# A change to a kernel

A Trainium2 kernel in Tile for eight cores. Each change is traced through the code before it is run; then its result is given, and at the end why.

## The inputs

From the reference program:

~~~python
kernel_name = 'mk_perceiver_d1_seqx_r4_56fbec'
~~~

The reference program's inputs, by name, type and shape, before any split over the cores:

~~~text
x: bfloat16 [128, 32, 256]
ctx_1024: bfloat16 [128, 257, 256]
L0_xattn_Wq: bfloat16 [256, 256]
L0_xattn_bq: bfloat16 [256]
L0_xattn_Wk: bfloat16 [256, 256]
L0_xattn_bk: bfloat16 [256]
L0_xattn_Wv: bfloat16 [256, 256]
L0_xattn_bv: bfloat16 [256]
L0_xattn_Wo: bfloat16 [256, 256]
L0_xattn_bo: bfloat16 [256]
L0_attn_in_w: bfloat16 [512, 256]
L0_attn_in_b: bfloat16 [512]
L0_attn_conv_w: bfloat16 [512, 1, 3]
L0_attn_conv_b: bfloat16 [512]
L0_attn_x_proj_w: bfloat16 [80, 512]
L0_attn_x_proj_b: bfloat16 [80]
L0_attn_dt_w: bfloat16 [512, 64]
L0_attn_dt_b: bfloat16 [512]
L0_attn_A_log: bfloat16 [512, 16]
L0_attn_D_param: bfloat16 [512]
L0_attn_out_w: bfloat16 [256, 512]
L0_attn_out_b: bfloat16 [256]
L0_ffn_w_gate: bfloat16 [1024, 256]
L0_ffn_w_up: bfloat16 [1024, 256]
L0_ffn_w_down: bfloat16 [256, 1024]
~~~

## The kernel

This version passes the check below.

~~~python
import concourse.bass as bass
from concourse import mybir
_BF = mybir.dt.bfloat16
_F16 = mybir.dt.float16
_F32 = mybir.dt.float32
_A = mybir.AluOpType
_F = mybir.ActivationFunctionType
_X = mybir.AxisListType.X
def input_shard_spec():
    ax = ("core_a", "core_b", "hbm")
    return {"x": (ax, None, None), "ctx_1024": (ax, None, None)}
def kernel(tc, ins, outs):
    nc = tc.nc
    x, ctx, out = ins["x"], ins["ctx_1024"], outs[0]
    V, S, G, T, D = nc.vector, nc.scalar, nc.gpsimd, nc.tensor, nc.sync
    NB, L, C = 16, 32, 256
    NT = 4
    with (
        tc.sbuf_pool(name="cst", bufs=1) as cp,
        tc.sbuf_pool(name="wk", bufs=2) as wp,
        tc.psum_pool(name="ps", bufs=2) as pp,
        tc.tile_pool(name="dr", bufs=1, space=bass.MemoryType.DRAM) as dp,
    ):
        pA_cm = tc.sbuf_pool(name="pA", bufs=1)
        pA = pA_cm.__enter__()
        def sa(shape, dt, name):
            return pA.tile(shape, dt, name=name)
        def sb(shape, dt, name):
            return cp.tile(shape, dt, name=name)
        def pbank(name="mm", bufs=5):
            return pp.tile([128, 512], _F32, name=name, tag=name, bufs=bufs)
        def ptr(name="tp", dt=_BF, bufs=3):
            return pp.tile([128, 1024], dt, name=name, tag="tp", bufs=bufs)
        def ldw(eng, name, key, pat, shape, mk=sa, **kw):
            t = mk(shape, _BF, name)
            eng.dma_start(out=t[:], in_=ins[key].rearrange(pat, **kw))
            return t
        ms = tc.manual_schedule()
        ms.__enter__()
        x_sb = sa([128, NT, C], _BF, "x_sb")
        xv = x.rearrange("b (t l) c -> l b t c", t=NT)
        for l in range(8):
            (S if l in (0, 3, 6) else D if l in (1, 4, 7) else G).dma_start(out=x_sb[l * 16:(l + 1) * 16, :, :], in_=xv[l])
        ident = sb([128, 128], _BF, "ident")
        G.memset(ident[:], 1.0)
        G.affine_select(out=ident[:], in_=ident[:], pattern=[[-1, 128]], compare_op=_A.is_equal,
                        fill=0.0, base=0, channel_multiplier=1)
        half = sb([128, 4], _F32, "half")
        G.memset(half[:], -0.5)
        wq = ldw(S, "wq", "L0_xattn_Wq", "(k p) c -> p k c", [128, 2, C], p=128)
        wk = ldw(S, "wkk", "L0_xattn_Wk", "(k p) c -> p k c", [128, 2, C], p=128)
        ctx_sb = sa([128, NB, 2, C], _BF, "ctx_sb")
        for g in range(4):
            D.dma_start(out=ctx_sb[:, g * 4:(g + 1) * 4],
                        in_=ctx[g * 4:(g + 1) * 4, 0:256, :].rearrange("b (p j) c -> p b j c", j=2))
        ctl = sa([16, C], _BF, "ctl")
        sm = sb([128, 104], _BF, "sm")
        with nc.allow_non_contiguous_dma(reason="small bias columns"):
            G.dma_start(out=sm[:, 92:94], in_=ins["L0_xattn_bq"].rearrange("(k p) -> p k", p=128))
        G.dma_start(out=ctl[:], in_=ctx[:, 256, :])
        G.dma_start(out=sm[:, 0:64], in_=ins["L0_attn_A_log"].rearrange("(p k) n -> p (k n)", k=4))
        G.dma_start(out=sm[:, 64:76], in_=ins["L0_attn_conv_w"].rearrange("(p k) o w -> p (k o w)", k=4))
        wo = ldw(D, "wo", "L0_xattn_Wo", "(k p) c -> p k c", [128, 2, C], p=128)
        wv = ldw(D, "wv", "L0_xattn_Wv", "(k p) c -> p k c", [128, 2, C], p=128)
        inw = ldw(D, "inw", "L0_attn_in_w", "(p k) c -> p k c", [128, 4, C], k=4)
        xpw = ldw(D, "xpw", "L0_attn_x_proj_w", "a b -> a b", [80, 512])
        dtw = ldw(D, "dtw", "L0_attn_dt_w", "(p k) c -> p k c", [128, 4, 64], k=4)
        outw = ldw(D, "outw", "L0_attn_out_w", "(k p) d -> p k d", [128, 2, 512], p=128)
        wg = ldw(D, "wg", "L0_ffn_w_gate", "(p k) c -> p k c", [128, 8, C], mk=sb, k=8)
        wu = ldw(D, "wu", "L0_ffn_w_up", "(p k) c -> p k c", [128, 8, C], mk=sb, k=8)
        wd = ldw(D, "wd", "L0_ffn_w_down", "(k p) i -> p k i", [128, 2, 1024], mk=sb, p=128)
        def ln_bn(src):
            st = wp.tile([128, 6], _F32, name="st", tag="st", bufs=4)
            V.bn_stats(st[:], src)
            return st
        def ln_stats(src, k, mvt):
            V.bn_aggr(mvt[:, k, :], ln_bn(src)[:])
        def ln_rstd(mvt, rs, a, b):
            V.tensor_scalar(rs[:, a:b], mvt[:, a:b, 1], 1e-5, None, _A.add)
            G.tensor_tensor(rs[:, a:b], rs[:, a:b], half[:, a:b], _A.pow)
        xnT = sa([128, 2, 512], _BF, "xnT")
        mva = sa([128, NT, 2], _F32, "mva")
        rsa = sa([128, NT], _F32, "rsa")
        ctl128 = sa([128, C], _BF, "ctl128")
        V.memset(ctl128[:], 0.0)
        sts = [ln_bn(x_sb[:, t, :]) for t in range(NT)]
        for t in range(NT):
            V.bn_aggr(mva[:, t, :], sts[t][:])
        ln_rstd(mva, rsa, 0, NT)
        q = G
        q.dma_start(out=sm[:, 76:80], in_=ins["L0_attn_in_b"].rearrange("(p k) -> p k", k=4))
        q.dma_start(out=sm[:, 80:84], in_=ins["L0_attn_conv_b"].rearrange("(p k) -> p k", k=4))
        q.dma_start(out=sm[:, 84:88], in_=ins["L0_attn_dt_b"].rearrange("(p k) -> p k", k=4))
        q.dma_start(out=sm[:, 88:92], in_=ins["L0_attn_D_param"].rearrange("(p k) -> p k", k=4))
        with nc.allow_non_contiguous_dma(reason="small bias columns"):
            q.dma_start(out=sm[:, 94:96], in_=ins["L0_xattn_bv"].rearrange("(k p) -> p k", p=128))
            q.dma_start(out=sm[0:80, 96:97], in_=ins["L0_attn_x_proj_b"].rearrange("(p o) -> p o", o=1))
        ctlb = sa([128, 4, C], _BF, "ctlb")
        for b in range(4):
            G.dma_start(out=ctlb[b * 32:(b + 1) * 32, :, :],
                        in_=ctx.rearrange("(g b) s c -> b s g c", b=4)[b, 256:257].broadcast_to([32, 4, C]))
        bob = sa([128, C], _BF, "bob")
        q.dma_start(out=bob[:], in_=ins["L0_xattn_bo"].rearrange("(o c) -> o c", o=1).broadcast_to([128, C]))
        oub = sb([128, C], _BF, "oub")
        q.dma_start(out=oub[:], in_=ins["L0_attn_out_b"].rearrange("(o c) -> o c", o=1).broadcast_to([128, C]))
        identh = sb([128, 128], _F16, "identh")
        G.tensor_copy(identh[:], ident[:])
        onesf = sb([128, 128], _F32, "onesf")
        G.memset(onesf[:], 1.0)
        hp = sa([128, 4, 34 * 16], _BF, "hp")
        for h in range(4):
            G.memset(hp[:, h, 0:16], 0.0)
            G.memset(hp[:, h, 33 * 16:34 * 16], 0.0)
        dtT = sb([80, 4, 128], _BF, "dtT")
        G.memset(dtT[:], 0.0)
        neg192 = sb([128, 1], _F32, "neg192")
        G.memset(neg192[:], -192.0)
        neg1536 = sb([128, 1], _F32, "neg1536")
        G.memset(neg1536[:], -1536.0)
        def w4(dst, pt):
            return dst
        m1 = sa([128, 2, C], _BF, "m1")
        ps = pbank()
        for k in range(2):
            for o in range(2):
                T.matmul(ps[:, k * 256:(k + 1) * 256], wq[:, o, k * 128:(k + 1) * 128], wk[:, o, :],
                         start=(o == 0), stop=(o == 1))
        S.activation(m1[:].rearrange("p k c -> p (k c)"), ps[:], _F.Copy, scale=1.0 / 16.0)
        ctT = sa([128, 2, NB, 258], _BF, "ctT")
        def ctx_tr(b2, eng):
            pt = ptr()
            ptv = pt[:].rearrange("p (k b j t) -> p k b j t", k=2, b=2, j=2)
            for k in range(2):
                for b in range(2):
                    for j in range(2):
                        T.transpose(ptv[:, k, b, j, :], ctx_sb[:, b2 * 2 + b, j, k * 128:(k + 1) * 128], ident[:])
            pt4 = pt[:].rearrange("p (k b s) -> p k b s", k=2, b=2)
            if eng is V:
                V.tensor_copy(ctT[:, :, b2 * 2:b2 * 2 + 2, 0:256], pt4)
            else:
                S.activation(ctT[:, :, b2 * 2:b2 * 2 + 2, 0:256], pt4, _F.Copy)
        ctx_tr(0, S)
        ctx_tr(1, S)
        pt = ptr()
        ptv = pt[:].rearrange("p (k t) -> p k t", k=2)
        for t in range(NT):
            xn = pA.tile([128, C], _BF, name="xn", tag="xn", bufs=4)
            V.tensor_scalar(xn[:], x_sb[:, t, :], mva[:, t, 0:1], rsa[:, t:t + 1], _A.subtract, _A.mult)
            for k in range(2):
                T.transpose(ptv[:, k, t * 128:(t + 1) * 128], xn[:, k * 128:(k + 1) * 128], ident[:])
        V.tensor_copy(xnT[:, 0, :], pt[:, 0:512])
        S.activation(xnT[:, 1, :], pt[:, 512:1024], _F.Copy)
        qb = sb([128, 2], _F32, "qb")
        ps = pbank()
        for k in range(2):
            for o in range(2):
                T.matmul(ps[:, k:k + 1], wk[:, o, k * 128:(k + 1) * 128], sm[:, 92 + o:93 + o],
                         start=(o == 0), stop=(o == 1))
        V.tensor_scalar(qb[:], ps[:, 0:2], 1.0 / 16.0, None, _A.mult)
        ctx_tr(2, V)
        qT = sa([128, 2, 512], _BF, "qT")
        for k in range(2):
            ps = pbank()
            for c in range(2):
                T.matmul(ps[:], m1[:, c, k * 128:(k + 1) * 128], xnT[:, c, :], start=(c == 0), stop=(c == 1))
            if k == 0:
                S.activation(qT[:, k, :], ps[:], _F.Identity, bias=qb[:, k:k + 1])
            else:
                V.tensor_scalar(qT[:, k, :], ps[:], qb[:, k:k + 1], None, _A.add)
        ctx_tr(3, S)
        V.tensor_copy(ctl128[0:16, :], ctl[:])
        pt = ptr()
        for k in range(2):
            T.transpose(pt[:, k * 128:(k + 1) * 128], ctl128[:, k * 128:(k + 1) * 128], ident[:])
        for k in range(2):
            V.tensor_copy(ctT[:, k, :, 256], pt[:, k * 128:k * 128 + 16])
        sf = sb([128, 104], _F32, "sf")
        V.tensor_copy(sf[:, 0:96], sm[:, 0:96])
        V.tensor_copy(sf[0:80, 96:97], sm[0:80, 96:97])
        negA = sb([128, 64], _F32, "negA")
        S.activation(negA[:], sf[:, 0:64], _F.Exp)
        G.tensor_scalar(negA[:], negA[:], -1.0, 0.0, _A.mult, _A.add)
        xb = sa([128, NT, C], _F32, "xb")
        for t in range(NT):
            G.tensor_tensor(xb[:, t, :], x_sb[:, t, :], bob[:], _A.add)
        diag = sb([128, 12, 128], _BF, "diag")
        diagA = sb([128, 64, 128], _BF, "diagA")
        for k in range(4):
            for w in range(3):
                G.tensor_scalar(diag[:, k * 3 + w, :], ident[:], sf[:, 64 + k * 3 + w:65 + k * 3 + w], 1.0, _A.mult, _A.mult)
        attT = sa([128, 2, 512], _BF, "attT")
        P, sr, PT, at, lt = [], [], [], [], []
        for g in range(4):
            ps = pbank()
            for b in range(4):
                for k in range(2):
                    T.matmul(ps[b * 32:(b + 1) * 32, 0:257],
                             qT[:, k, :].rearrange("p (l b) -> p b l", b=16)[:, g * 4 + b, :],
                             ctT[:, k, g * 4 + b, 0:257], start=(k == 0), stop=(k == 1),
                             tile_position=(0, b * 32))
            if g < 2:
                ctx_tr(g * 2 + 4, V)
                ctx_tr(g * 2 + 5, S)
            nm = sa([128, 1], _F32, "nm%d" % g)
            V.tensor_reduce(nm[:], ps[:, 0:257], _X, _A.max, negate=True)
            P.append(sa([128, 258], _BF, "P%d" % g))
            sr.append(sa([128, 2], _F32, "sr%d" % g))
            S.activation(P[g][:, 0:257], ps[:, 0:257], _F.Exp, bias=nm[:], accum_out=sr[g][:, 0:1])
        woT = sa([128, 2, C], _BF, "woT")
        wovT = sa([128, 2, C], _BF, "wovT")
        bvb = sa([128, 2, 128], _BF, "bvb")
        def pt_stage(g):
            pt = ptr()
            for j in range(2):
                T.transpose(pt[:, j * 128:(j + 1) * 128], P[g][:, j * 128:(j + 1) * 128], ident[:])
            PT.append(pA.tile([128, 2, 128], _BF, name="PT", tag="PT", bufs=4))
            V.tensor_copy(PT[g][:].rearrange("p j t -> p (j t)"), pt[:, 0:256])
            V.tensor_copy(sr[g][:, 1:2], P[g][:, 256:257])
            V.reciprocal(sr[g][:, 0:1], sr[g][:, 0:1])
            V.tensor_tensor(sr[g][:, 1:2], sr[g][:, 1:2], sr[g][:, 0:1], _A.mult)
            lt.append(pA.tile([128, C], _BF, name="lt", tag="lt", bufs=4))
            G.tensor_scalar(lt[g][:], ctlb[:, g, :], sr[g][:, 1:2], 1.0, _A.mult, _A.mult)
        def av_stage(g):
            ps2 = pbank()
            for b in range(4):
                for j in range(2):
                    T.matmul(ps2[b * 32:(b + 1) * 32, 0:256], PT[g][:, j, b * 32:(b + 1) * 32],
                             ctx_sb[:, g * 4 + b, j, :], start=(j == 0), stop=(j == 1),
                             tile_position=(0, b * 32))
            at.append(pA.tile([128, C], _BF, name="at", tag="at", bufs=4))
            V.scalar_tensor_tensor(at[g][:], ps2[:, 0:256], sr[g][:, 0:1], lt[g][:], _A.mult, _A.add)
        def at_stage(g):
            pt = ptr()
            for k in range(2):
                T.transpose(pt[:, k * 128:(k + 1) * 128], at[g][:, k * 128:(k + 1) * 128], ident[:])
            S.activation(attT[:].rearrange("p k (l b) -> p k b l", b=16)[:, :, g * 4:(g + 1) * 4, :],
                         pt[:, 0:256].rearrange("p (k b l) -> p k b l", k=2, b=4), _F.Copy)
        pt_stage(0)
        pt_stage(1)
        pt_stage(2)
        av_stage(0)
        pt_stage(3)
        av_stage(1)
        at_stage(0)
        av_stage(2)
        at_stage(1)
        av_stage(3)
        pt = ptr()
        for m in range(2):
            for o in range(2):
                T.transpose(pt[:, m * 256 + o * 128:m * 256 + (o + 1) * 128], wo[:, o, m * 128:(m + 1) * 128], ident[:])
        S.activation(woT[:].rearrange("p k c -> p (k c)"), pt[:, 0:512], _F.Copy)
        for m in range(2):
            V.tensor_copy(bvb[:, m, :], sm[:, 94 + m:95 + m].broadcast_to([128, 128]))
        at_stage(2)
        at_stage(3)
        ps = pbank()
        for c in range(2):
            for m in range(2):
                T.matmul(ps[:, c * 256:(c + 1) * 256], wv[:, m, c * 128:(c + 1) * 128], woT[:, m, :],
                         start=(m == 0), stop=(m == 1))
        S.activation(wovT[:].rearrange("p k c -> p (k c)"), ps[:], _F.Copy)
        def mkdiagA(a, b, eng):
            for k in range(a, b):
                if eng is S:
                    S.activation(diagA[:, k, :], ident[:], _F.Copy, scale=negA[:, k:k + 1])
                else:
                    eng.tensor_scalar(diagA[:, k, :], ident[:], negA[:, k:k + 1], 1.0, _A.mult, _A.mult)
        x1 = sb([128, NT, C], _F32, "x1")
        xn1T = sa([128, 2, 512], _BF, "xn1T")
        mvb = sa([128, NT, 2], _F32, "mvb")
        rsb = sa([128, NT], _F32, "rsb")
        for t in range(NT):
            ps = pbank()
            tl = slice(t * 128, (t + 1) * 128)
            for k in range(2):
                T.matmul(ps[:, 0:256], xnT[:, k, tl], woT[:, k, :], start=(k == 0), stop=False)
            for k in range(2):
                T.matmul(ps[:, 0:256], bvb[:, k, :], woT[:, k, :], start=False, stop=False)
            for k in range(2):
                T.matmul(ps[:, 0:256], attT[:, k, tl], wovT[:, k, :], start=False, stop=(k == 1))
            V.tensor_tensor(x1[:, t, :], ps[:, 0:256], xb[:, t, :], _A.add)
            if t:
                sts[t - 1] = ln_bn(x1[:, t - 1, :])
            if t > 1:
                V.bn_aggr(mvb[:, t - 2, :], sts[t - 2][:])
            if t == 3:
                ln_rstd(mvb, rsb, 0, 2)
        sts[3] = ln_bn(x1[:, 3, :])
        V.bn_aggr(mvb[:, 2, :], sts[2][:])
        V.bn_aggr(mvb[:, 3, :], sts[3][:])
        ln_rstd(mvb, rsb, 2, 4)
        inwT = sa([128, 2, 4, 128], _BF, "inwT")
        pt = ptr()
        ptv = pt[:].rearrange("p (k h d) -> p k h d", k=2, h=4)
        for k in range(2):
            for h in range(4):
                T.transpose(ptv[:, k, h, :], inw[:, h, k * 128:(k + 1) * 128], ident[:])
        S.activation(inwT[:].rearrange("p k h d -> p (k h d)"), pt[:], _F.Copy)
        mkdiagA(16, 48, G)
        asum = sb([128, 8], _F32, "asum")
        ws = sb([128, 8], _F32, "ws")
        wgT = sb([128, 2, 1024], _BF, "wgT")
        wuT = sb([128, 2, 1024], _BF, "wuT")
        wdT = sb([128, 8, C], _BF, "wdT")
        owT = sb([128, 4, C], _BF, "owT")
        def q_abs(i):
            jnk = wp.tile([128, 1024], _BF, name="jnk", tag="gs")
            wf = (wg, wu, wd)[i][:].rearrange("p k c -> p (k c)")
            for k in range(2):
                S.activation(jnk[:], wf[:, k * 1024:(k + 1) * 1024], _F.Abs, accum_out=asum[:, k * 3 + i:k * 3 + i + 1])
        def q_scale():
            ps = pbank()
            for k in range(2):
                T.matmul(ps[:, 0:3], onesf[:], asum[:, k * 3:k * 3 + 3], start=(k == 0), stop=(k == 1))
            V.tensor_scalar(ws[:, 0:3], ps[:, 0:3], 1.0 / 262144.0, 1e-5, _A.mult, _A.max)
            V.reciprocal(ws[:, 3:6], ws[:, 0:3])
            V.tensor_scalar(ws[:, 0:3], ws[:, 0:3], 1.0 / 127.0, None, _A.mult)
        def q_round(i, eng):
            tb = (wg, wu, wd)[i][:].rearrange("p k c -> p (k c)")
            eng.tensor_scalar(tb, tb, ws[:, 3 + i:4 + i], 192.0, _A.mult, _A.add)
            V.tensor_scalar(tb, tb, 193.0, 191.0, _A.min, _A.max)
        def q_tr(i, c, eng):
            tb = (wg, wu, wd)[i][:].rearrange("p k c -> p (k c)")
            pt = ptr()
            if i < 2:
                dst = (wgT, wuT)[i][:, c, :]
                for k in range(8):
                    T.transpose(pt[:, k * 128:(k + 1) * 128], tb[:, k * 256 + c * 128:k * 256 + (c + 1) * 128], ident[:])
            else:
                tbv = tb.rearrange("p (o i k) -> p o k i", o=2, k=8)
                dst = wdT[:, c * 4:(c + 1) * 4, :].rearrange("p k c -> p (k c)")
                for k in range(4):
                    for o in range(2):
                        T.transpose(pt[:, k * 256 + o * 128:k * 256 + (o + 1) * 128], tbv[:, o, c * 4 + k, :], ident[:])
            if eng is V:
                V.tensor_scalar(dst, pt[:], -192.0, None, _A.add)
            else:
                S.activation(dst, pt[:], _F.Identity, bias=neg192[:])
        for i in range(3):
            q_abs(i)
        xpT = sb([128, 4, 80], _BF, "xpT")
        pt = ptr()
        for h in range(4):
            T.transpose(pt[:, h * 128:h * 128 + 80],
                        xpw[:].rearrange("a (p k) -> a k p", k=4)[:, h, :], ident[0:80, 0:80])
        V.tensor_copy(xpT[:], pt[:, 0:512].rearrange("p (h a) -> p h a", h=4)[:, :, 0:80])
        pt = ptr()
        for h in range(4):
            T.transpose(pt[0:64, h * 128:(h + 1) * 128], dtw[:, h, :], ident[:])
        V.tensor_copy(dtT[0:64].rearrange("p h d -> p (h d)"), pt[0:64, 0:512])
        pt = ptr()
        for h in range(4):
            for o in range(2):
                T.transpose(pt[:, h * 256 + o * 128:h * 256 + (o + 1) * 128],
                            outw[:, o, :].rearrange("a (p k) -> a k p", k=4)[:, h, :], ident[:])
        S.activation(owT[:].rearrange("p h c -> p (h c)"), pt[:], _F.Copy)
        pt1 = ptr()
        ptv = pt1[:].rearrange("p (k t) -> p k t", k=2)
        for t in range(NT):
            xn = pA.tile([128, C], _BF, name="xn1", tag="xn", bufs=4)
            V.tensor_scalar(xn[:], x1[:, t, :], mvb[:, t, 0:1], rsb[:, t:t + 1], _A.subtract, _A.mult)
            for k in range(2):
                T.transpose(ptv[:, k, t * 128:(t + 1) * 128], xn[:, k * 128:(k + 1) * 128], ident[:])
        V.tensor_copy(xn1T[:, 0, :], pt1[:, 0:512])
        S.activation(xn1T[:, 1, :], pt1[:, 512:1024], _F.Copy)
        uT = sb([128, 4, 512], _BF, "uT")
        def inproj(h):
            ps = pbank()
            for k in range(2):
                T.matmul(ps[:], inwT[:, k, h, :], xn1T[:, k, :], start=(k == 0), stop=(k == 1))
            if h % 2:
                V.tensor_scalar(hp[:, h, 16:16 + 512], ps[:], sf[:, 76 + h:77 + h], None, _A.add)
            else:
                S.activation(hp[:, h, 16:16 + 512], ps[:], _F.Identity, bias=sf[:, 76 + h:77 + h])
        def conv(h):
            ps = pbank()
            for w in range(3):
                T.matmul(ps[:], diag[:, h * 3 + w, :], hp[:, h, w * 16:w * 16 + 512], start=(w == 0), stop=(w == 2))
            S.activation(uT[:, h, :], ps[:], _F.Silu, bias=sf[:, 80 + h:81 + h])
        inproj(0)
        inproj(1)
        inproj(2)
        conv(0)
        inproj(3)
        conv(1)
        conv(2)
        conv(3)
        q_scale()
        q_round(0, V)
        q_round(1, V)
        xd = sb([80, 512], _BF, "xd")
        ps = pbank()
        for h in range(4):
            T.matmul(ps[0:80, :], xpT[:, h, :], uT[:, h, :], start=(h == 0), stop=(h == 3))
        V.tensor_scalar(xd[:], ps[0:80, :], sf[0:80, 96:97], None, _A.add)
        Bd = dp.tile([512, 16], _BF, name="Bd")
        Bdv = Bd[:].rearrange("(l n) b -> n l b", n=16)
        D.dma_start(out=Bdv, in_=xd[64:80, :].rearrange("n (l b) -> n l b", b=16))
        Bbc = sb([128, L * 256], _BF, "Bbc")
        for i in range(4):
            D.dma_start(out=Bbc[:, i * 2048:(i + 1) * 2048],
                        in_=Bd[i * 128:(i + 1) * 128, :].rearrange("(o a) b -> o (a b)", o=1).broadcast_to([128, 2048]))
        de = sb([128, 4, 512], _BF, "de")
        du = sb([128, 4, 512], _BF, "du")
        uD = sb([128, 4, 512], _BF, "uD")
        for h in range(4):
            ps = pbank()
            T.matmul(ps[:], dtT[:, h, :], xd[:], start=True, stop=True)
            S.activation(de[:, h, :], ps[:], _F.Softplus, bias=sf[:, 84 + h:85 + h])
            V.tensor_tensor(du[:, h, :], de[:, h, :], uT[:, h, :], _A.mult)
        mkdiagA(48, 64, G)
        mkdiagA(0, 16, V)
        q_tr(0, 0, V)
        q_tr(0, 1, V)
        q_tr(1, 0, V)
        q_tr(1, 1, V)
        for h in range(4):
            G.tensor_scalar(uD[:, h, :], uT[:, h, :], sf[:, 88 + h:89 + h], 1.0, _A.mult, _A.mult)
        for t in range(NT):
            G.tensor_tensor(x1[:, t, :], x1[:, t, :], oub[:], _A.add)
        pA_cm.__exit__(None, None, None)
        pB_cm = tc.sbuf_pool(name="pB", bufs=1, reuse_waits="tile")
        pB = pB_cm.__enter__()
        dq = [pB.tile([128, 8, 4, 16, 16], _F16, name="dA%d" % t, tag="dA", bufs=2) for t in range(NT)]
        cq = [pB.tile([128, 8, 4, 16, 16], _BF, name="cc%d" % t, tag="cc", bufs=3) for t in range(NT)]
        mine = [sb([128, C], _BF, "mine%d" % t) for t in range(NT)]
        mvc = sb([128, NT, 2], _F32, "mvc")
        rsc = sb([128, NT], _F32, "rsc")
        def exps(t):
            for h in range(4):
                for ng in range(4):
                    ps = pbank()
                    for n in range(4):
                        T.matmul(ps[:, n * 128:(n + 1) * 128], diagA[:, h * 16 + ng * 4 + n, :],
                                 de[:, h, t * 128:(t + 1) * 128], start=True, stop=True)
                    S.activation(dq[t][:, :, h, ng * 4:(ng + 1) * 4, :].rearrange("p l n b -> p n l b"),
                                 ps[:].rearrange("p (n l b) -> p n l b", n=4, l=8), _F.Exp)
        def dbu(eng, l):
            eng.tensor_tensor(
                cq[l // 8][:, l % 8],
                Bbc[:, l * 256:(l + 1) * 256].rearrange("p (o n b) -> p o n b", o=1, n=16).broadcast_to([128, 4, 16, 16]),
                du[:].rearrange("p h (l o b) -> p h l o b", o=1, b=16)[:, :, l].broadcast_to([128, 4, 16, 16]), _A.mult)
        def step(l):
            t, p = l // 8, l - 1
            tms = []
            for k in range(2):
                tm = wp.tile([128, 2, 16, 16], _BF, name="tm%d" % k, tag="tm%d" % k, bufs=2)
                V.tensor_tensor(tm[:], dq[t][:, l % 8, k * 2:k * 2 + 2], cq[p // 8][:, p % 8, k * 2:k * 2 + 2], _A.mult)
                tms.append(tm)
            for k in range(2):
                V.tensor_tensor(cq[t][:, l % 8, k * 2:k * 2 + 2], cq[t][:, l % 8, k * 2:k * 2 + 2], tms[k][:], _A.add)
        nps = {}
        def nsum(t, q):
            if q == 0:
                nps[t] = pbank()
            o = nps[t][:, q * 128:(q + 1) * 128]
            T.matmul(o, ident[:], uD[:].rearrange("p h (l b) -> p h l b", b=16)[:, :, t * 8 + q * 2:t * 8 + q * 2 + 2, :],
                     start=True, stop=False)
            for n in range(16):
                T.matmul(o, ident[:], cq[t][:, q * 2:q * 2 + 2, :, n, :].rearrange("p l h b -> p h l b"),
                         start=False, stop=(n == 15))
        def ffn(t):
            ps = nps[t]
            yT = wp.tile([128, 4, 128], _BF, name="yT", tag="yT")
            S.activation(yT[:].rearrange("p h (q m) -> p h q m", q=4), ps[:].rearrange("p (q h m) -> p h q m", q=4, h=4), _F.Copy)
            ps = pbank()
            for h in range(4):
                T.matmul(ps[:, 0:256], yT[:, h, :], owT[:, h, :], start=(h == 0), stop=(h == 3))
            yield 0
            x2 = wp.tile([128, C], _F32, name="x2", tag="x2", bufs=4)
            V.tensor_tensor(x2[:], ps[:, 0:256], x1[:, t, :], _A.add)
            ln_stats(x2[:], t, mvc)
            V.tensor_scalar(rsc[:, t:t + 1], mvc[:, t, 1:2], 1e-5, None, _A.add)
            G.tensor_tensor(rsc[:, t:t + 1], rsc[:, t:t + 1], half[:, 0:1], _A.pow)
            xn = wp.tile([128, C], _F32, name="xn2", tag="xn2")
            V.tensor_scalar(xn[:], x2[:], mvc[:, t, 0:1], None, _A.subtract)
            am = wp.tile([128, 4], _F32, name="am", tag="am")
            V.tensor_reduce(am[:, 0:1], xn[:], _X, _A.max, apply_absolute_value=True)
            yield 1
            V.tensor_scalar(am[:, 0:1], am[:, 0:1], rsc[:, t:t + 1], 1e-5, _A.mult, _A.max)
            V.reciprocal(am[:, 1:2], am[:, 0:1])
            V.tensor_scalar(am[:, 1:2], am[:, 1:2], rsc[:, t:t + 1], 127.0, _A.mult, _A.mult)
            xq = wp.tile([128, C], _F16, name="xq", tag="xq")
            V.tensor_scalar(xq[:], xn[:], am[:, 1:2], 1536.0, _A.mult, _A.add)
            sg = wp.tile([128, 2], _F32, name="sg", tag="sg")
            V.tensor_scalar(sg[:], ws[:, 0:2], am[:, 0:1], None, _A.mult)
            pt = ptr(dt=_F16)
            for k in range(2):
                T.transpose(pt[:, k * 128:(k + 1) * 128], xq[:, k * 128:(k + 1) * 128], identh[:])
            yield 2
            xqT = wp.tile([128, 2, 128], _BF, name="xqT", tag="xqT")
            V.tensor_scalar(xqT[:].rearrange("p k t -> p (k t)"), pt[:, 0:256], -1536.0, None, _A.add)
            gs = wp.tile([128, 1024], _BF, name="gs", tag="gs")
            hr = wp.tile([128, 1024], _BF, name="hr", tag="hr")
            pu = []
            for i in range(2):
                ps = pbank()
                for k in range(2):
                    T.matmul(ps[:], xqT[:, k, :], wgT[:, k, i * 512:(i + 1) * 512], start=(k == 0), stop=(k == 1))
                S.activation(gs[:, i * 512:(i + 1) * 512], ps[:], _F.Silu, scale=sg[:, 0:1])
                ps = pbank()
                pu.append(ps)
                for k in range(2):
                    T.matmul(ps[:], xqT[:, k, :], wuT[:, k, i * 512:(i + 1) * 512], start=(k == 0), stop=(k == 1))
            yield 3
            ah = wp.tile([128, 4], _F32, name="ah", tag="ah")
            for i in range(2):
                V.tensor_tensor(hr[:, i * 512:(i + 1) * 512], pu[i][:], gs[:, i * 512:(i + 1) * 512], _A.mult)
                V.tensor_reduce(ah[:, i:i + 1], hr[:, i * 512:(i + 1) * 512], _X, _A.max, apply_absolute_value=True)
            yield 4
            V.tensor_scalar(ah[:, 0:1], ah[:, 0:1], ah[:, 1:2], sg[:, 1:2], _A.max, _A.mult)
            V.tensor_scalar(ah[:, 0:1], ah[:, 0:1], 1e-5, None, _A.max)
            V.reciprocal(ah[:, 1:2], ah[:, 0:1])
            V.tensor_scalar(ah[:, 1:2], ah[:, 1:2], sg[:, 1:2], 127.0, _A.mult, _A.mult)
            hq = wp.tile([128, 1024], _F16, name="hq", tag="hq")
            V.tensor_scalar(hq[:], hr[:], ah[:, 1:2], 1536.0, _A.mult, _A.add)
            V.tensor_scalar(ah[:, 2:3], ah[:, 0:1], ws[:, 2:3], None, _A.mult)
            hqT = wp.tile([128, 8, 128], _BF, name="hqT", tag="hqT")
            hqv = hq[:].rearrange("p (k i) -> p k i", k=8)
            pts = []
            for j in range(2):
                pt = ptr(dt=_F16)
                pts.append(pt)
                for k in range(4):
                    T.transpose(pt[:, k * 128:(k + 1) * 128], hqv[:, j * 4 + k, :], identh[:])
            yield 5
            hd = hqT[:].rearrange("p k t -> p (k t)")
            S.activation(hd[:, 512:1024], pts[1][:, 0:512], _F.Identity, bias=neg1536[:])
            V.tensor_scalar(hd[:, 0:512], pts[0][:, 0:512], -1536.0, None, _A.add)
            ps = pbank()
            for k in range(8):
                T.matmul(ps[:, 0:256], hqT[:, k, :], wdT[:, k, :], start=(k == 0), stop=(k == 7))
            yield 6
            V.scalar_tensor_tensor(mine[t][:], ps[:, 0:256], ah[:, 2:3], x2[:], _A.mult, _A.add)
            yield 7
        exps(0)
        for l in range(12):
            dbu(V, l)
        for t in range(1, 2):
            exps(t)
        q_round(2, V)
        q_tr(2, 0, S)
        q_tr(2, 1, S)
        ld = 12
        offs = (4, 5, 6, 9, 10, 11, 13)
        fs = {}
        for l in range(1, L):
            step(l)
            while ld < min(L, 12 + int(l * 0.9)):
                dbu(G, ld)
                ld += 1
            if l % 2 == 1:
                nsum(l // 8, (l % 8) // 2)
            if l % 8 == 7:
                t = l // 8
                fs[t] = ffn(t)
                next(fs[t])
                if t + 2 < NT:
                    exps(t + 2)
            for t in range(NT - 1):
                e = l - (t * 8 + 7)
                if e in offs:
                    next(fs[t])
        for e in range(25, 45):
            for t in range(NT):
                if t < NT - 1 and 31 - (t * 8 + 7) >= 99:
                    continue
                k = L - 1 + (e - 24) - (t * 8 + 7)
                if k in offs:
                    next(fs[t])
        ms.__exit__(None, None, None)
        every = [dp.tile([8, 16, 8, C], _BF, name="ev%d" % t) for t in range(NT)]
        ov = out.rearrange("b (t l) c -> b t (l c)", t=NT)
        with tc.collective(replica_groups=[list(range(8))], shared_outs=[e[:] for e in every], sems=NT) as cc_:
            inc = [cc_.remote_dma_broadcast_einops(every[t][:], mine[t][:], remote_sem=cc_.sems[t], repeat="R (l b) f -> S R b l f", sizes={"b": 16})
                   for t in range(NT)]
            for t in range(NT):
                cc_.wait_inc(cc_.sems[t], inc[t], acquire=[every[t][:]])
        for t in range(NT):
            D.dma_start(out=ov[:, t], in_=every[t][:].rearrange("r b l c -> (r b) (l c)"))
        pB_cm.__exit__(None, None, None)
~~~

## The check

Each version is built for the chip and then run in the instruction-level simulator with its race detector on. The run must end, and the outputs must be finite and agree with the reference within bounds. A version can fail by a data race, a semaphore race, a deadlock, NaN or inf, wrong values, a read of memory that it has not written, or a refusal by the build. The simulator fills memory that was never written with NaN and refuses most reads of bytes that still belong to an earlier tile. Tile gives a tile its slot at its first write; tiles of one tag take their slots in the order in which the code first writes them, while other ready work may be reordered; a deadlock over slots is found when the kernel is built.

## Change 1, to the kernel above

~~~diff
--- before.py
+++ after.py
@@ -185,9 +185,6 @@
             G.tensor_tensor(xb[:, t, :], x_sb[:, t, :], bob[:], _A.add)
         diag = sb([128, 12, 128], _BF, "diag")
         diagA = sb([128, 64, 128], _BF, "diagA")
-        for k in range(4):
-            for w in range(3):
-                G.tensor_scalar(diag[:, k * 3 + w, :], ident[:], sf[:, 64 + k * 3 + w:65 + k * 3 + w], 1.0, _A.mult, _A.mult)
         attT = sa([128, 2, 512], _BF, "attT")
         P, sr, PT, at, lt = [], [], [], [], []
         for g in range(4):
@@ -235,69 +232,6 @@
                 T.transpose(pt[:, k * 128:(k + 1) * 128], at[g][:, k * 128:(k + 1) * 128], ident[:])
             S.activation(attT[:].rearrange("p k (l b) -> p k b l", b=16)[:, :, g * 4:(g + 1) * 4, :],
                          pt[:, 0:256].rearrange("p (k b l) -> p k b l", k=2, b=4), _F.Copy)
-        pt_stage(0)
-        pt_stage(1)
-        pt_stage(2)
-        av_stage(0)
-        pt_stage(3)
-        av_stage(1)
-        at_stage(0)
-        av_stage(2)
-        at_stage(1)
-        av_stage(3)
-        pt = ptr()
-        for m in range(2):
-            for o in range(2):
-                T.transpose(pt[:, m * 256 + o * 128:m * 256 + (o + 1) * 128], wo[:, o, m * 128:(m + 1) * 128], ident[:])
-        S.activation(woT[:].rearrange("p k c -> p (k c)"), pt[:, 0:512], _F.Copy)
-        for m in range(2):
-            V.tensor_copy(bvb[:, m, :], sm[:, 94 + m:95 + m].broadcast_to([128, 128]))
-        at_stage(2)
-        at_stage(3)
-        ps = pbank()
-        for c in range(2):
-            for m in range(2):
-                T.matmul(ps[:, c * 256:(c + 1) * 256], wv[:, m, c * 128:(c + 1) * 128], woT[:, m, :],
-                         start=(m == 0), stop=(m == 1))
-        S.activation(wovT[:].rearrange("p k c -> p (k c)"), ps[:], _F.Copy)
-        def mkdiagA(a, b, eng):
-            for k in range(a, b):
-                if eng is S:
-                    S.activation(diagA[:, k, :], ident[:], _F.Copy, scale=negA[:, k:k + 1])
-                else:
-                    eng.tensor_scalar(diagA[:, k, :], ident[:], negA[:, k:k + 1], 1.0, _A.mult, _A.mult)
-        x1 = sb([128, NT, C], _F32, "x1")
-        xn1T = sa([128, 2, 512], _BF, "xn1T")
-        mvb = sa([128, NT, 2], _F32, "mvb")
-        rsb = sa([128, NT], _F32, "rsb")
-        for t in range(NT):
-            ps = pbank()
-            tl = slice(t * 128, (t + 1) * 128)
-            for k in range(2):
-                T.matmul(ps[:, 0:256], xnT[:, k, tl], woT[:, k, :], start=(k == 0), stop=False)
-            for k in range(2):
-                T.matmul(ps[:, 0:256], bvb[:, k, :], woT[:, k, :], start=False, stop=False)
-            for k in range(2):
-                T.matmul(ps[:, 0:256], attT[:, k, tl], wovT[:, k, :], start=False, stop=(k == 1))
-            V.tensor_tensor(x1[:, t, :], ps[:, 0:256], xb[:, t, :], _A.add)
-            if t:
-                sts[t - 1] = ln_bn(x1[:, t - 1, :])
-            if t > 1:
-                V.bn_aggr(mvb[:, t - 2, :], sts[t - 2][:])
-            if t == 3:
-                ln_rstd(mvb, rsb, 0, 2)
-        sts[3] = ln_bn(x1[:, 3, :])
-        V.bn_aggr(mvb[:, 2, :], sts[2][:])
-        V.bn_aggr(mvb[:, 3, :], sts[3][:])
-        ln_rstd(mvb, rsb, 2, 4)
-        inwT = sa([128, 2, 4, 128], _BF, "inwT")
-        pt = ptr()
-        ptv = pt[:].rearrange("p (k h d) -> p k h d", k=2, h=4)
-        for k in range(2):
-            for h in range(4):
-                T.transpose(ptv[:, k, h, :], inw[:, h, k * 128:(k + 1) * 128], ident[:])
-        S.activation(inwT[:].rearrange("p k h d -> p (k h d)"), pt[:], _F.Copy)
-        mkdiagA(16, 48, G)
         asum = sb([128, 8], _F32, "asum")
         ws = sb([128, 8], _F32, "ws")
         wgT = sb([128, 2, 1024], _BF, "wgT")
@@ -337,8 +271,77 @@
                 V.tensor_scalar(dst, pt[:], -192.0, None, _A.add)
             else:
                 S.activation(dst, pt[:], _F.Identity, bias=neg192[:])
-        for i in range(3):
-            q_abs(i)
+        def mkdiagA(a, b, eng):
+            for k in range(a, b):
+                if eng is S:
+                    S.activation(diagA[:, k, :], ident[:], _F.Copy, scale=negA[:, k:k + 1])
+                else:
+                    eng.tensor_scalar(diagA[:, k, :], ident[:], negA[:, k:k + 1], 1.0, _A.mult, _A.mult)
+        q_abs(0)
+        pt_stage(0)
+        pt_stage(1)
+        pt_stage(2)
+        av_stage(0)
+        pt_stage(3)
+        av_stage(1)
+        at_stage(0)
+        av_stage(2)
+        at_stage(1)
+        av_stage(3)
+        pt = ptr()
+        for m in range(2):
+            for o in range(2):
+                T.transpose(pt[:, m * 256 + o * 128:m * 256 + (o + 1) * 128], wo[:, o, m * 128:(m + 1) * 128], ident[:])
+        S.activation(woT[:].rearrange("p k c -> p (k c)"), pt[:, 0:512], _F.Copy)
+        for m in range(2):
+            V.tensor_copy(bvb[:, m, :], sm[:, 94 + m:95 + m].broadcast_to([128, 128]))
+        at_stage(2)
+        at_stage(3)
+        ps = pbank()
+        for c in range(2):
+            for m in range(2):
+                T.matmul(ps[:, c * 256:(c + 1) * 256], wv[:, m, c * 128:(c + 1) * 128], woT[:, m, :],
+                         start=(m == 0), stop=(m == 1))
+        S.activation(wovT[:].rearrange("p k c -> p (k c)"), ps[:], _F.Copy)
+        for k in range(4):
+            for w in range(3):
+                G.tensor_scalar(diag[:, k * 3 + w, :], ident[:], sf[:, 64 + k * 3 + w:65 + k * 3 + w], 1.0, _A.mult, _A.mult)
+        q_abs(1)
+        q_abs(2)
+        mkdiagA(0, 20, G)
+        x1 = sb([128, NT, C], _F32, "x1")
+        xn1T = sa([128, 2, 512], _BF, "xn1T")
+        mvb = sa([128, NT, 2], _F32, "mvb")
+        rsb = sa([128, NT], _F32, "rsb")
+        for t in range(NT):
+            ps = pbank()
+            tl = slice(t * 128, (t + 1) * 128)
+            for k in range(2):
+                T.matmul(ps[:, 0:256], xnT[:, k, tl], woT[:, k, :], start=(k == 0), stop=False)
+            for k in range(2):
+                T.matmul(ps[:, 0:256], bvb[:, k, :], woT[:, k, :], start=False, stop=False)
+            for k in range(2):
+                T.matmul(ps[:, 0:256], attT[:, k, tl], wovT[:, k, :], start=False, stop=(k == 1))
+            V.tensor_tensor(x1[:, t, :], ps[:, 0:256], xb[:, t, :], _A.add)
+            if t:
+                sts[t - 1] = ln_bn(x1[:, t - 1, :])
+            if t > 1:
+                V.bn_aggr(mvb[:, t - 2, :], sts[t - 2][:])
+            if t == 3:
+                ln_rstd(mvb, rsb, 0, 2)
+        sts[3] = ln_bn(x1[:, 3, :])
+        V.bn_aggr(mvb[:, 2, :], sts[2][:])
+        V.bn_aggr(mvb[:, 3, :], sts[3][:])
+        ln_rstd(mvb, rsb, 2, 4)
+        inwT = sa([128, 2, 4, 128], _BF, "inwT")
+        pt = ptr()
+        ptv = pt[:].rearrange("p (k h d) -> p k h d", k=2, h=4)
+        for k in range(2):
+            for h in range(4):
+                T.transpose(ptv[:, k, h, :], inw[:, h, k * 128:(k + 1) * 128], ident[:])
+        S.activation(inwT[:].rearrange("p k h d -> p (k h d)"), pt[:], _F.Copy)
+        q_scale()
+        mkdiagA(20, 64, G)
         xpT = sb([128, 4, 80], _BF, "xpT")
         pt = ptr()
         for h in range(4):
@@ -349,12 +352,6 @@
         for h in range(4):
             T.transpose(pt[0:64, h * 128:(h + 1) * 128], dtw[:, h, :], ident[:])
         V.tensor_copy(dtT[0:64].rearrange("p h d -> p (h d)"), pt[0:64, 0:512])
-        pt = ptr()
-        for h in range(4):
-            for o in range(2):
-                T.transpose(pt[:, h * 256 + o * 128:h * 256 + (o + 1) * 128],
-                            outw[:, o, :].rearrange("a (p k) -> a k p", k=4)[:, h, :], ident[:])
-        S.activation(owT[:].rearrange("p h c -> p (h c)"), pt[:], _F.Copy)
         pt1 = ptr()
         ptv = pt1[:].rearrange("p (k t) -> p k t", k=2)
         for t in range(NT):
@@ -380,15 +377,14 @@
             S.activation(uT[:, h, :], ps[:], _F.Silu, bias=sf[:, 80 + h:81 + h])
         inproj(0)
         inproj(1)
+        q_round(0, V)
         inproj(2)
         conv(0)
         inproj(3)
+        q_round(1, V)
         conv(1)
         conv(2)
         conv(3)
-        q_scale()
-        q_round(0, V)
-        q_round(1, V)
         xd = sb([80, 512], _BF, "xd")
         ps = pbank()
         for h in range(4):
@@ -409,12 +405,6 @@
             T.matmul(ps[:], dtT[:, h, :], xd[:], start=True, stop=True)
             S.activation(de[:, h, :], ps[:], _F.Softplus, bias=sf[:, 84 + h:85 + h])
             V.tensor_tensor(du[:, h, :], de[:, h, :], uT[:, h, :], _A.mult)
-        mkdiagA(48, 64, G)
-        mkdiagA(0, 16, V)
-        q_tr(0, 0, V)
-        q_tr(0, 1, V)
-        q_tr(1, 0, V)
-        q_tr(1, 1, V)
         for h in range(4):
             G.tensor_scalar(uD[:, h, :], uT[:, h, :], sf[:, 88 + h:89 + h], 1.0, _A.mult, _A.mult)
         for t in range(NT):
@@ -535,19 +525,29 @@
             V.scalar_tensor_tensor(mine[t][:], ps[:, 0:256], ah[:, 2:3], x2[:], _A.mult, _A.add)
             yield 7
         exps(0)
-        for l in range(12):
+        for l in range(10):
             dbu(V, l)
+        q_tr(0, 0, V)
+        q_tr(0, 1, V)
+        q_tr(1, 0, V)
+        q_tr(1, 1, S)
+        pt = ptr()
+        for h in range(4):
+            for o in range(2):
+                T.transpose(pt[:, h * 256 + o * 128:h * 256 + (o + 1) * 128],
+                            outw[:, o, :].rearrange("a (p k) -> a k p", k=4)[:, h, :], ident[:])
+        S.activation(owT[:].rearrange("p h c -> p (h c)"), pt[:], _F.Copy)
         for t in range(1, 2):
             exps(t)
         q_round(2, V)
         q_tr(2, 0, S)
         q_tr(2, 1, S)
-        ld = 12
+        ld = 10
         offs = (4, 5, 6, 9, 10, 11, 13)
         fs = {}
         for l in range(1, L):
             step(l)
-            while ld < min(L, 12 + int(l * 0.9)):
+            while ld < min(L, 10 + int(l * 0.9)):
                 dbu(G, ld)
                 ld += 1
             if l % 2 == 1:
~~~

### Trace

1. Hunks, in order.
   - The `diag` fill (12 G writes) leaves its place before the attention loop.
   - The attention tail, `mkdiagA`, the `x1` loop, `inwT` and `mkdiagA(16, 48, G)` leave their place.
   - They return after the `q_*` helpers. `q_abs(0)` now goes ahead of `pt_stage`. The `diag` fill, `q_abs(1)`, `q_abs(2)` and `mkdiagA(0, 20, G)` follow `wovT`. `q_scale()` and `mkdiagA(20, 64, G)` follow `inwT`.
   - The `outw` to `owT` transposes (tag `tp`) leave their place before `pt1`.
   - `q_round(0, V)` goes between `inproj` calls and `q_round(1, V)` after `inproj(3)`, and the old `q_scale` goes.
   - The old `mkdiagA(48, 64, G)`, `mkdiagA(0, 16, V)` and the four `q_tr` calls go.
   - After `exps(0)`: `dbu` runs 10 times instead of 12, then come the four `q_tr` calls (the last on S), then the `outw` transposes. `ld` starts at 10.

2. Does `diag` still precede its reader? The fill reads `ident` and `sf`, both written earlier. Its first read is `T.matmul(ps[:], diag[:, h * 3 + w, :], ...)` in `conv(0)`, well after the fill. All twelve slices are written, so this one closes.

3. Is `diagA` complete? `mkdiagA(0, 20, G)` and `mkdiagA(20, 64, G)` give 0..63 with no gap. The reader is `exps(0)`, index `h * 16 + ng * 4 + n`, maximum 63. The function is now defined before its first call. `negA` is written by S and then scaled by G before the attention loop. All 64 slices go to G with the form `scalar1, 1.0, _A.mult, _A.mult` on SBUF operands, as slices 16 to 63 already did.

4. Do the quantisation scales have their inputs? `asum` columns are `k * 3 + i`, so three `q_abs` calls write columns 0..5, and `q_scale` reads 0:3 and 3:6 afterwards. `ws[:, 3 + i]` is then read by `q_round`. `jnk` uses tag `gs` with `bufs=2`; each `q_abs` call takes one tile, and the third takes the slot of the first, whose ACT writes stand earlier on the same queue. `q_abs` reads unrounded `wg`, `wu`, `wd`, and the first rounding still comes later. Nothing wrong is found here.

5. Is the GpSimd queue order circular? `ln_rstd(mvb, rsb, ...)` now stands behind `diag` and `mkdiagA(0, 20, G)`. Those need only `ident`, `sf` and `negA`, which wait for nothing later. This costs time only.

6. Does the scan still get its `cq` rows? After step l, `ld` reaches `min(32, 10 + int(l * 0.9))`.
   - First trips: l = 1 gives 10, and l = 2 gives 11. Step 2 needs row 2, present among 0..9.
   - Middle: after l = 9, `ld` is 18, and step 10 needs row 10.
   - Last: after l = 24, `ld` is 31, after l = 25 it is 32, and step 31 needs row 31.
   - The fourth `cc` tile is first written with row 24, at l = 17 (10 + 15 = 25). The readers of `cq[0]` are step 8 and `nsum(0, 3)` at l = 7, both earlier. Three `cc` slots therefore suffice.

7. Are the moved `q_tr` calls sound? `wg` and `wu` are made with `mk=sb`, so they live in `cst`, as do `wgT` and `wuT`. `q_round(0)` and `q_round(1)` precede. The S form of `q_tr` uses `bias=neg192[:]`, memset near the start. `wgT` is first read in `ffn(0)` after its yields, beyond l = 7. PSUM is still five `mm` plus three `tp` banks, eight in all. This part closes.

8. Where does the moved transpose block read from? Its source is `outw[:, o, :].rearrange("a (p k) -> a k p", k=4)[:, h, :]`. The load is `outw = ldw(D, "outw", ..., [128, 2, 512], p=128)`, with no `mk`. The default is `mk=sa`, and `sa` returns `pA.tile(...)`. So `outw` lives in pool `pA`, unlike `wg`, `wu` and `wd`.

9. Is `pA` still open there? The text runs `pA_cm.__exit__(None, None, None)`, then opens `pB` with `reuse_waits="tile"`, then `exps(0)`, ten `dbu` calls, four `q_tr` calls, and only then the `outw` transposes. In the earlier version they stood before `pt1`, inside `pA`. The read is now after the pool's exit, and no line copies `outw` elsewhere or reloads it.

10. Do `pB` tiles reach those bytes? A `dA` slot is 8·4·16·16·2 = 16384 B, and two take 32768. A `cc` slot is also 16384, and three take 49152. `pB` wants 81920 B in total. In `pA`, counting in load order, the tiles before `outw` are `x_sb` 2048, `wq` 1024, `wkk` 1024, `ctx_sb` 16384, `ctl` 512, `wo` 1024, `wv` 1024, `inw` 2048, `xpw` 1024 and `dtw` 512. That is 26624 B, and `outw` would cover 26624 to 28672 if tiles are laid in that order. If `pB` begins at the same base, its range covers this.
   Which slot covers it depends on placement, which is not printed. With slots laid in order of first write, `dq[0]` takes 0 to 16384 and `cq[0]` takes 16384 to 32768, and `dbu(V, 0)` to `dbu(V, 7)` fill that before the transposes. With each tag laid as a block, it is the second `dA` slot, written by `exps(1)` just after the transposes.

11. Does a wait protect the late read? `reuse_waits="tile"` makes a new tile wait on earlier users of the old bytes. If it counts only users up to the pool's exit, nothing holds the `dbu` writes back for these transposes, and `outw` is read from bytes that belong to another tile. If the release of `outw` waits for every accessor, the late transposes included, a `pB` write ahead of them can wait on work behind it: `dbu` would hold V, while the `q_tr` calls before the transposes also need V. That would be a cycle found at build time. The printed lines do not show which reading holds, nor whether the builder rejects the use outright.

12. Weighing. Steps 2 to 7 close. The one fault is `outw`, a `pA` tile read after `pA_cm.__exit__`, in space handed to `dA` and `cc`. It is ahead of every output, since `owT` feeds `ffn(0)`. The likeliest first sign is a read of bytes that no longer belong to that tile. A slot deadlock at build, or a refusal, comes next. A pass needs both a tolerated late use and a placement that spares those 2048 bytes until the read.

Verdict before the run: it reads memory that it has not written, or goes out of bounds (chance of passing: 9 in 100).

### Result

The version deadlocked.

~~~text
concourse.bass_interp.DeadlockException: Deadlock detected!
Tile mm_848 (needed by I-849, InstMatmult from kernel.py::425) is waiting for a slot of tag 'mm' (without tag= or offset=, a tile's tag is its name) of pool 'ps' (bufs=5); all of that tag's slots are held by mm_818, mm_824, mm_830, mm_836, mm_842.
If the tiles on a line above must be live at the same time, raise bufs= for their tag or give some of them another tag.
Core 0, ins I-800, BassTilePoolBoundary (release boundary of pool pA) from kernel.py::412 deadlocked waiting for instruction I-965, InstMatmult from kernel.py::537 to complete in instruction I-800
Core 0, ins I-800, BassTilePoolBoundary (release boundary of pool pA) from kernel.py::412 deadlocked waiting for instruction I-966, InstMatmult from kernel.py::537 to complete in instruction I-800
Core 0, ins I-800, BassTilePoolBoundary (release boundary of pool pA) from kernels/tile_own_fa535
~~~

## Trying a fix

Steps 8, 9 and 11 found it: I-965 and I-966 (line 537) are the `outw` transposes; I-800, the release boundary of `pA`, waits for them. Likely `exps(0)` is held behind it, keeping five `mm` banks. `outw` must outlive `pA`; `mk=sb` keeps the transposes late.

~~~diff
--- before.py
+++ after.py
@@ -66,5 +66,5 @@
         xpw = ldw(D, "xpw", "L0_attn_x_proj_w", "a b -> a b", [80, 512])
         dtw = ldw(D, "dtw", "L0_attn_dt_w", "(p k) c -> p k c", [128, 4, 64], k=4)
-        outw = ldw(D, "outw", "L0_attn_out_w", "(k p) d -> p k d", [128, 2, 512], p=128)
+        outw = ldw(D, "outw", "L0_attn_out_w", "(k p) d -> p k d", [128, 2, 512], mk=sb, p=128)
         wg = ldw(D, "wg", "L0_ffn_w_gate", "(p k) c -> p k c", [128, 8, C], mk=sb, k=8)
         wu = ldw(D, "wu", "L0_ffn_w_up", "(p k) c -> p k c", [128, 8, C], mk=sb, k=8)
~~~

With `outw` in `cst`, no read of a `pA` tile stands behind the pool's exit, so the boundary waits only for earlier work. The new cost is 2048 B per partition. Counted from the shapes, `cst` reaches about 92400 B, `wk` 31000 and `pB` 81920, about 205400 of the about 212,800 usable. The `cq` and PSUM orders close on a recount. A second fault hidden by the deadlock remains the main risk. Chance of passing: 88 in 100.

The patched version passed the check.

The patched version passed, which confirms that `outw` in `pA` held the build and that the larger `cst` fits. It was not run on a chip. The patch cures the fault for the check and keeps every move of the change; it gives up 2048 B per partition of `cst` for the whole kernel. The byte total was not measured. The other place to mend is the transpose block, put back ahead of the exit of `pA`, which would undo that move.

## Why change 1 failed

The release of a pool waits for every accessor of its tiles, late ones included; the boundary's waits in the message show it. The cycle closes through PSUM: a bank of `exps(0)` is emptied only into `dq[0]`, whose space waits for the late transposes, and these stand behind on TensorE. Before change 1 they stood ahead of `pt1`, inside `pA`'s lifetime.

On a chip. The build stops while the instructions are being ordered, so no program exists and nothing reaches a chip.

The trace in hindsight. Step 12 ranked a stale read first and a slot deadlock second, which was the wrong way round. Step 11 left open whether the release waits for late accessors, though Tile's releases depend on all accessors of a tile; taking that rule settles for deadlock.

Step 11's cycle ran through V: `dbu` held, with `q_tr` behind it. That one is plausible (not run), but TensorE stops sooner. Step 7 counted "five `mm` plus three `tp` banks" and closed without asking who empties them. `exps(0)` loops 4 by 4, so it makes 16 calls of `pbank()`. Five banks against sixteen, with the `outw` transposes printed after them, gives the stop before the run. Step 10 left the byte placement open, and the boundary that waits in the message is that of the whole pool. Its sizes do serve the repair, since `cst`, `wk` and `pB` must still fit together in the patched version.

To carry over. When a change moves a read past the exit of the tile's pool, list the work ordered ahead of that read which needs the next pool's space, and see what that work holds: PSUM slots, or its place in an engine's queue. If the read cannot issue until that space is given, the release and the read wait on each other.
